# A change to a kernel

A Trainium2 kernel in Tile for eight cores. Each change is traced through the code before it is run; then its result is given, and at the end why.

## The inputs

From the reference program:

~~~python
kernel_name = 'mk_flamingo_gated_d1_seqx_r4_d9bd2f'
~~~

The reference program's inputs, by name, type and shape, before any split over the cores:

~~~text
x: bfloat16 [4, 1024, 256]
ctx_768: bfloat16 [4, 154, 192]
g_xattn: bfloat16 [1]
g_ffn: bfloat16 [1]
L0_xattn_Wq: bfloat16 [256, 1024]
L0_xattn_Wk: bfloat16 [192, 1024]
L0_xattn_Wv: bfloat16 [192, 1024]
L0_xattn_Wo: bfloat16 [1024, 256]
L0_xattn_bo: bfloat16 [256]
L0_ffn_up: bfloat16 [8, 512, 256]
L0_ffn_gate: bfloat16 [8, 512, 256]
L0_ffn_down: bfloat16 [8, 256, 512]
L0_ffn_router: bfloat16 [8, 256]
L0_ffn_w_up_s: bfloat16 [512, 256]
L0_ffn_w_gate_s: bfloat16 [512, 256]
L0_ffn_w_down_s: bfloat16 [256, 512]
~~~

## The kernel

This version passes the check below.

~~~python
import concourse.bass as bass
from concourse import mybir
from concourse.libnrt import PhysicalAddress, get_dma_mask_from_physical, logical_to_physical_core_id
from concourse.masks import make_identity
F32 = mybir.dt.float32
F16 = mybir.dt.float16
BF = mybir.dt.bfloat16
I32 = mybir.dt.int32
ACT = mybir.ActivationFunctionType
ALU = mybir.AluOpType
AX = mybir.AxisListType
EN = mybir.EngineType
PSUM = bass.MemoryType.PSUM
B4 = ("core_a", "core_b")
ALL = ("core_a", "core_b", "hbm")
NS = 1024
def input_shard_spec():
    return {
        "x": (B4, "hbm", None),
        "ctx_768": (B4, None, None),
        "L0_ffn_up": (ALL, None, None),
        "L0_ffn_gate": (ALL, None, None),
        "L0_ffn_down": (ALL, None, None),
        "L0_ffn_w_up_s": (ALL, None),
        "L0_ffn_w_gate_s": (ALL, None),
        "L0_ffn_w_down_s": (ALL, None),
    }
def send_mask(src, dst, node):
    return get_dma_mask_from_physical(logical_to_physical_core_id(src, node), logical_to_physical_core_id(dst, node))
def kernel(tc, ins, outs):
    with tc.manual_schedule(engines={EN.PE, EN.DVE, EN.Activation}):
        _body(tc, ins, outs)
def _body(tc, ins, outs):
    nc = tc.nc
    out = outs[0]
    mm = nc.tensor.matmul
    act = nc.scalar.activation
    V = nc.vector
    groups = [list(range(8))]
    sk = dict(skip_group_check=True)
    with (
        tc.tile_pool(name="cst", bufs=1) as cst,
        tc.tile_pool(name="wrk", bufs=2) as wrk,
        tc.tile_pool(name="acc", bufs=1, space=PSUM) as accp,
        tc.tile_pool(name="ps", bufs=6, space=PSUM) as psp,
    ):
        def PS(shape, dt=F32):
            return psp.tile(shape, dt, name="p1")
        att_cm = tc.tile_pool(name="att", bufs=1)
        att = att_cm.__enter__()
        xt = cst.tile([128, 4, 256], BF, name="xt")
        xsrc = ins["x"][0].rearrange("(p t) d -> p t d", t=4)
        nc.sync.dma_start(out=xt[:, 0:2, :], in_=xsrc[:, 0:2, :])
        nc.scalar.dma_start(out=xt[:, 2:4, :], in_=xsrc[:, 2:4, :])
        cm = att.tile([77, 2, 192], BF, name="cm")
        nc.sync.dma_start(out=cm[:], in_=ins["ctx_768"][0].rearrange("(p a) d -> p a d", a=2))
        wk = att.tile([96, 2, 1024], BF, name="wk")
        nc.scalar.dma_start(out=wk[:], in_=ins["L0_xattn_Wk"].rearrange("(k p) n -> p k n", p=96))
        wq = att.tile([128, 2, 1024], BF, name="wq")
        nc.sync.dma_start(out=wq[:], in_=ins["L0_xattn_Wq"].rearrange("(k p) n -> p k n", p=128))
        gld = att.tile([128, 4, 256], BF, name="gld")
        uld = att.tile([128, 4, 256], BF, name="uld")
        dld = att.tile([128, 2, 512], BF, name="dld")
        sgl = att.tile([64, 256], BF, name="sgl")
        sul = att.tile([64, 256], BF, name="sul")
        sdl = att.tile([32, 512], BF, name="sdl")
        wv = att.tile([96, 2, 1024], BF, name="wv")
        nc.sync.dma_start(out=gld[:], in_=ins["L0_ffn_gate"][0].rearrange("(m p) c -> p m c", p=128))
        nc.sync.dma_start(out=uld[:], in_=ins["L0_ffn_up"][0].rearrange("(m p) c -> p m c", p=128))
        nc.sync.dma_start(out=sgl[:], in_=ins["L0_ffn_w_gate_s"][:, :])
        nc.sync.dma_start(out=sul[:], in_=ins["L0_ffn_w_up_s"][:, :])
        nc.sync.dma_start(out=sdl[:], in_=ins["L0_ffn_w_down_s"][:, :])
        nc.sync.dma_start(out=wv[:], in_=ins["L0_xattn_Wv"].rearrange("(k p) n -> p k n", p=96))
        nc.sync.dma_start(out=dld[:], in_=ins["L0_ffn_down"][0].rearrange("(m p) c -> p m c", p=128))
        wo = att.tile([128, 8, 256], BF, name="wo")
        nc.sync.dma_start(out=wo[:], in_=ins["L0_xattn_Wo"].rearrange("(k p) n -> p k n", p=128))
        rt = att.tile([8, 256], BF, name="rt")
        gx = cst.tile([128, 1], BF, name="gx")
        gf = cst.tile([128, 1], BF, name="gf")
        bo = att.tile([1, 256], BF, name="bo")
        nc.scalar.preload_act_table_set("natural_log_exp_and_others")
        eps = cst.tile([128, 1], F32, name="eps")
        V.memset(eps[:], 1e-5)
        warm = att.tile([128, 512], BF, name="warm")
        V.memset(warm[:], 0.0)
        idb = cst.tile([128, 128], BF, name="idb")
        make_identity(nc, idb[:])
        nc.gpsimd.dma_start(out=rt[:], in_=ins["L0_ffn_router"][:, :])
        nc.gpsimd.dma_start(out=gx[:], in_=ins["g_xattn"][:].unsqueeze(0).partition_broadcast(128))
        nc.gpsimd.dma_start(out=gf[:], in_=ins["g_ffn"][:].unsqueeze(0).partition_broadcast(128))
        nc.gpsimd.dma_start(out=bo[:], in_=ins["L0_xattn_bo"][:].unsqueeze(0))
        idh = cst.tile([128, 128], F16, name="idh")
        KR = att.tile([128, 8, 128], F16, name="KR")
        nc.gpsimd.memset(KR[:], 0.0)
        Vm = att.tile([128, 16, 65], F16, name="Vm")
        Vr = att.tile([128, 16, 65], F16, name="Vr")
        nc.gpsimd.memset(Vm[:, :, 64:65], 1.0)
        nc.gpsimd.memset(Vr[:], 0.0)
        for q in range(4):
            nc.gpsimd.memset(Vr[32 * q:32 * q + 26, q::4, 64:65], 1.0)
        def iota_f(shape, pattern, nm, dt=F32, base=0, mult=0):
            t = cst.tile(shape, dt, name=nm)
            nc.gpsimd.iota(t[:], pattern=pattern, base=base, channel_multiplier=mult,
                           allow_small_or_imprecise_dtypes=True)
            return t
        slot_i = iota_f([128, NS], [[1, NS]], "slot_i", F16)
        part_i = iota_f([128, 8], [[128, 8]], "part_i", mult=1)
        wgt_e = iota_f([128, 4, 8], [[0, 4], [-1, 8]], "wgt_e", base=8)
        thr = iota_f([128, 8, 7], [[0, 8], [64, 7]], "thr", base=64)
        doff = iota_f([128, 8], [[-64, 8]], "doff", base=448)
        blk_i = iota_f([1, 8, 8], [[1, 8], [0, 8]], "blk_i")
        e64 = iota_f([1, 32], [[0, 4], [64, 8]], "e64", F16)
        upper = cst.tile([128, 128], F16, name="upper")
        ones = cst.tile([128, 128], F16, name="ones")
        below = cst.tile([128, 8, 8], F32, name="below")
        nc.gpsimd.memset(ones[:], 1.0)
        nc.gpsimd.memset(below[:], 1.0)
        nc.gpsimd.affine_select(out=upper[:], in_=ones[:], pattern=[[1, 128]], compare_op=ALU.is_gt, fill=0.0,
                                base=0, channel_multiplier=-1)
        nc.gpsimd.affine_select(out=below[:], in_=below[:], pattern=[[1, 8], [-1, 8]], compare_op=ALU.is_gt, fill=0.0,
                                base=0, channel_multiplier=0)
        wps = PS([128, 512])
        def heat(n):
            for i in range(n):
                mm(wps[:], warm[:, 0:128], warm[:], start=True, stop=True)
        heat(7)
        def tanh_g(g, nm):
            e = cst.tile([128, 1], F32, name=nm + "e")
            act(e[:], g[:], ACT.Exp, scale=2.0)
            V.tensor_scalar(e[:], e[:], 1.0, None, op0=ALU.add)
            r = cst.tile([128, 1], F32, name=nm + "r")
            V.reciprocal(r[:], e[:])
            t = cst.tile([128, 1], F32, name=nm)
            V.tensor_scalar(t[:], r[:], -2.0, 1.0, op0=ALU.mult, op1=ALU.add)
            return t
        def ln_half(src, dst, h, nm):
            mv = cst.tile([128, 2, 2], F32, name="%smv%d" % (nm, h))
            for i in range(2):
                st = wrk.tile([128, 6], F32, name=nm + "st")
                V.bn_stats(st[:], src[:, 2 * h + i, :])
                V.bn_aggr(mv[:, i, :], st[:])
            ln = cst.tile([128, 2], F32, name="%sln%d" % (nm, h))
            act(ln[:], mv[:, :, 1], ACT.Ln, bias=eps[:])
            rs = cst.tile([128, 2], F32, name="%srs%d" % (nm, h))
            act(rs[:], ln[:], ACT.Exp, scale=-0.5)
            return mv, rs
        def ln_apply(src, dst, h, mv, rs):
            for i in range(2):
                V.tensor_scalar(dst[:, 2 * h + i, :], src[:, 2 * h + i, :], mv[:, i, 0:1], rs[:, i:i + 1],
                                op0=ALU.subtract, op1=ALU.mult)
        xln = att.tile([128, 4, 256], F16, name="xln")
        st1 = [ln_half(xt, xln, 0, "l1")]
        V.tensor_copy(idh[:], idb[:])
        st1.append(ln_half(xt, xln, 1, "l1"))
        for h in range(2):
            ln_apply(xt, xln, h, *st1[h])
        cT = att.tile([96, 2, 154], BF, name="cT")
        for k in range(2):
            p = PS([96, 2, 78], BF)
            for a in range(2):
                nc.tensor.transpose(p[:, a, 0:77], cm[:, a, 96 * k:96 * k + 96], idb[0:77, 0:77])
            nc.scalar.copy(cT[:, k, :].rearrange("p (a j) -> p a j", a=2), p[:, :, 0:77])
        heat(3)
        KT = att.tile([128, 8, 128], F16, name="KT")
        xT = att.tile([128, 2, 512], F16, name="xT")
        pr = PS([128, 8, 26])
        def K(n):
            p = PS([128, 4, 128])
            for i in range(4):
                m = 4 * n + i
                for k in range(2):
                    w = wk[:, k, 128 * m:128 * m + 128]
                    mm(p[:, i, :], w, cT[:, k, 0:128], start=(i == 0 and k == 0), stop=k == 1, **sk)
                    mm(pr[:, m, :], w, cT[:, k, 128:154], start=(m == 0 and k == 0), stop=k == 1, **sk)
            nc.scalar.copy(KT[:, 4 * n:4 * n + 4, :], p[:])
        K(0)
        for k in range(2):
            p = PS([128, 512], F16)
            for t in range(4):
                nc.tensor.transpose(p[:, t * 128:(t + 1) * 128], xln[:, t, k * 128:(k + 1) * 128], idh[:])
            (V.tensor_copy if k == 0 else nc.scalar.copy)(xT[:, k, :], p[:])
        K(1)
        for hb in range(2):
            d = KR[64 * hb:64 * hb + 64, :, :]
            d = bass.AP(d.tensor, d.offset + 32 * hb, [list(d.ap[0]), [256, 4], [192, 2], [1, 26]])
            V.tensor_copy(d, pr[64 * hb:64 * hb + 64, :, :].rearrange("p (a i) j -> p a i j", i=2))
        QT = att.tile([128, 8, 512], F16, name="QT")
        O = att.tile([128, 4, 1024], F16, name="O")
        OT = att.tile([128, 8, 512], F16, name="OT")
        rcp = att.tile([128, 16, 4], F32, name="rcp")
        PT = {}
        x2p = accp.tile([128, 4, 256], F32, name="x2p")
        def Q(m):
            p = PS([128, 512])
            for k in range(2):
                mm(p[:], wq[:, k, 128 * m:128 * m + 128], xT[:, k, :], start=k == 0, stop=k == 1)
            (nc.scalar.copy if m in (1, 3) else V.tensor_copy)(QT[:, m, :], p[:])
        def Sr(g):
            p = PS([128, 512])
            for i in range(2):
                mm(p[:], KR[:, 2 * g + i, :], QT[:, 2 * g + i, :], start=i == 0, stop=i == 1)
            t = wrk.tile([128, 512], BF, name="PTr")
            act(t[:], p[:], ACT.Exp, scale=0.125)
            PT[g] = [t]
        def Sm(m):
            g, i = m // 2, m % 2
            ps = [PS([128, 512]) for j in range(2)]
            for j in range(2):
                mm(ps[j][:], KT[64 * j:64 * j + 64, m, :], QT[64 * j:64 * j + 64, m, :], start=True, stop=True)
            for j in range(2):
                t = wrk.tile([128, 512], BF, name="PTm%d" % (2 * i + j))
                act(t[:], ps[j][:], ACT.Exp, scale=0.125)
                PT[g].append(t)
        def av_one(g, t, rem, mains, r):
            p = PS([128, 4, 65])
            mm(p[:], rem, Vr[:, 4 * g:4 * g + 4, :], start=True, stop=False, **sk)
            for j in range(4):
                mm(p[:, j, :], mains[j], Vm[:, 4 * g + j, :], start=False, stop=j == 3, **sk)
            V.reciprocal(r, p[:, :, 64])
            V.tensor_tensor(O[:, t, 256 * g:256 * g + 256].rearrange("p (h d) -> p h d", d=64), p[:, :, 0:64],
                            r.unsqueeze(2).broadcast_to([128, 4, 64]), op=ALU.mult)
        def AV(g, t):
            ts = slice(128 * t, 128 * t + 128)
            av_one(g, t, PT[g][0][:, ts], [PT[g][1 + j][:, ts] for j in range(4)], rcp[:, 4 * g + t, :])
        def T(m):
            p = PS([128, 512], F16)
            for t in range(4):
                nc.tensor.transpose(p[:, 128 * t:128 * t + 128], O[:, t, 128 * m:128 * m + 128], idh[:])
            (V.tensor_copy if m == 7 else nc.scalar.copy)(OT[:, m, :], p[:])
        def Xin():
            for t in range(4):
                mm(x2p[:, t, :], idb[:], xt[:, t, :], start=t % 2 == 0, stop=False, **sk)
                mm(x2p[:, t, :], ones[0:1, :], bos[:], start=False, stop=False, **sk)
        def Wo(g):
            for t in range(4):
                for m in (2 * g, 2 * g + 1):
                    mm(x2p[:, t, :], OT[:, m, 128 * t:128 * t + 128], wos[:, m, :], start=False, stop=m == 7, **sk)
        def Vproj():
            for n in range(2):
                p = PS([128, 512])
                for k in range(2):
                    mm(p[:], cT[:, k, 0:128], wv[:, k, 512 * n:512 * n + 512], start=k == 0, stop=k == 1)
                (nc.scalar.copy if n == 0 else V.tensor_copy)(
                    Vm[:, 8 * n:8 * n + 8, 0:64], p[:].rearrange("p (h d) -> p h d", d=64))
            p = PS([128, 4, 64])
            wvh = wv[:].rearrange("p k (g q d) -> p k g q d", q=4, d=64)
            for k in range(2):
                for q in range(4):
                    mm(p[32 * q:32 * q + 26, :, :], cT[:, k, 128:154], wvh[:, k, :, q, :], start=k == 0, stop=k == 1,
                       **sk)
            for q in range(4):
                V.tensor_copy(Vr[32 * q:32 * q + 26, q::4, 0:64], p[32 * q:32 * q + 26, :, :])
        mineA = att.tile([128, 2432], BF, name="mineA")
        mineB = att.tile([128, 1024], BF, name="mineB")
        wA = cst.tile([128, 8, 2432], BF, name="wA")
        wB = cst.tile([128, 8, 1024], BF, name="wB")
        res = cst.tile([128, 1024], BF, name="res")
        def trGU(j):
            w = (gld, uld)[j]
            for k in range(2):
                p = PS([128, 512], BF)
                for m in range(4):
                    nc.tensor.transpose(p[:, 128 * m:128 * m + 128], w[:, m, 128 * k:128 * k + 128], idb[:])
                o = (2 * j + k) * 512
                (V.tensor_copy if k else nc.scalar.copy)(mineA[:, o:o + 512], p[:])
        def trS():
            p = PS([128, 384], BF)
            for j, w in enumerate((sgl, sul)):
                for k in range(2):
                    nc.tensor.transpose(p[:, (2 * j + k) * 64:(2 * j + k) * 64 + 64], w[:, 128 * k:128 * k + 128],
                                        idb[0:64, 0:64])
            for k in range(4):
                nc.tensor.transpose(p[:, 256 + 32 * k:288 + 32 * k], sdl[:, 128 * k:128 * k + 128], idb[0:32, 0:32])
            V.tensor_copy(mineA[:, 2048:2432], p[:])
        def trD():
            for hp in range(2):
                p = PS([128, 512], BF)
                for k in range(2):
                    for c in range(2):
                        nc.tensor.transpose(p[:, (2 * k + c) * 128:(2 * k + c) * 128 + 128],
                                            dld[:, c, 128 * (2 * hp + k):128 * (2 * hp + k) + 128], idb[:])
                (V.tensor_copy if hp else nc.scalar.copy)(mineB[:, 512 * hp:512 * hp + 512], p[:])
        Q(0)
        Q(1)
        trGU(0)
        Sr(0)
        Sm(0)
        trGU(1)
        Sm(1)
        trS()
        Q(2)
        Q(3)
        Vproj()
        trD()
        with tc.collective(replica_groups=groups, shared_outs=[wA[:], wB[:]], sems=2) as cc:
            i0 = cc.remote_dma_broadcast_einops(wA[:], mineA[:], remote_sem=cc.sems[0], repeat="R p f -> S p R f")
            i1 = cc.remote_dma_broadcast_einops(wB[:], mineB[:], remote_sem=cc.sems[1], repeat="R p f -> S p R f")
            cc.wait_inc(cc.sems[0], i0, acquire=[wA[:]])
            cc.wait_inc(cc.sems[1], i1, acquire=[wB[:]])
        wS = cst.tile([128, 4, 512], BF, name="wS")
        nc.gpsimd.tensor_copy(wS[:].rearrange("p a (r f) -> p a r f", f=64),
                              wA[:, :, 2048:2304].rearrange("p r (a f) -> p a r f", a=4))
        tgx = tanh_g(gx, "tgx")
        tgf = tanh_g(gf, "tgf")
        wos = att.tile([128, 8, 256], F16, name="wos")
        V.tensor_scalar(wos[:], wo[:], tgx[:], None, op0=ALU.mult)
        bos = att.tile([1, 256], F16, name="bos")
        nc.gpsimd.tensor_scalar(bos[:], bo[:], tgx[0:1, :], None, op0=ALU.mult)
        rT = cst.tile([128, 2, 8], BF, name="rT")
        p = PS([128, 2, 8], BF)
        for k in range(2):
            nc.tensor.transpose(p[:, k, :], rt[:, 128 * k:128 * k + 128], idb[0:8, 0:8])
        V.tensor_copy(rT[:], p[:])
        for g in range(4):
            if g < 3:
                Sr(g + 1)
            if g:
                T(2 * g - 2)
            AV(g, 0)
            if g < 3:
                Sm(2 * g + 2)
            if g:
                T(2 * g - 1)
            AV(g, 1)
            if g < 2:
                Q(2 * g + 4)
            if g < 3:
                Sm(2 * g + 3)
            AV(g, 2)
            if g < 2:
                Q(2 * g + 5)
            AV(g, 3)
            if g == 0:
                Xin()
            else:
                Wo(g - 1)
        good = att.tile([128, 64], F32, name="good")
        V.tensor_scalar(good[:], rcp[:].rearrange("p a b -> p (a b)"), 1e30, None, op0=ALU.is_lt)
        goodh = att.tile([128, 64], F16, name="goodh")
        V.scalar_tensor_tensor(goodh[:], rcp[:].rearrange("p a b -> p (a b)"), 1e-30, good[:], op0=ALU.is_gt,
                               op1=ALU.mult)
        p = PS([1, 64])
        mm(p[:], ones[:, 0:1], goodh[:], start=True, stop=True)
        ngood = cst.tile([1, 1], F32, name="ngood")
        V.tensor_reduce(ngood[:], p[:], axis=AX.X, op=ALU.add)
        badi = cst.tile([1, 1], I32, name="badi")
        V.tensor_scalar(badi[:], ngood[:], 8191.5, None, op0=ALU.is_lt)
        _, bad = nc.values_load_multi_w_load_instructions(
            badi[0:1, 0:1], engines=[EN.PE, EN.DVE, EN.Activation], min_val=0, max_val=1,
            skip_runtime_bounds_check_because="result of a comparison")
        Prz = att.tile([128, 128], BF, name="Prz")
        nc.gpsimd.memset(Prz[:], 0.0)
        T(6)
        T(7)
        Wo(3)
        with tc.If(bad[0] > 0, preferred_fallthrough_block=False):
            for g in range(4):
                sPTm = wrk.tile([128, 4, 512], BF, name="sPTm")
                sPTr = wrk.tile([128, 512], BF, name="sPTr")
                for t in range(4):
                    ts = slice(128 * t, 128 * t + 128)
                    pm = [PS([128, 2, 128]) for j in range(2)]
                    pr = PS([128, 2, 2, 32])
                    for i in range(2):
                        m = 2 * g + i
                        for j in range(2):
                            r = slice(64 * j, 64 * j + 64)
                            mm(pm[j][:, i, :], QT[r, m, ts], KT[r, m, :], start=i == 0, stop=True, **sk)
                        mm(pr[:, i, :, :], QT[:, m, ts], KR[:, m, 64 * i:64 * i + 64], start=i == 0, stop=True, **sk)
                    mx1 = wrk.tile([128, 2, 2], F32, name="smx1")
                    for j in range(2):
                        V.tensor_reduce(mx1[:, :, j], pm[j][:], axis=AX.X, op=ALU.max)
                    mx2 = wrk.tile([128, 2, 2], F32, name="smx2")
                    V.tensor_reduce(mx2[:], pr[:, :, :, 0:26], axis=AX.X, op=ALU.max)
                    V.tensor_tensor(mx1[:], mx1[:], mx2[:], op=ALU.max)
                    d = wrk.tile([128, 2, 2, 154], F32, name="sd")
                    for j in range(2):
                        V.tensor_tensor(d[:, :, j, 0:128], pm[j][:], mx1[:, :, j].unsqueeze(2).broadcast_to([128, 2, 128]),
                                        op=ALU.subtract)
                    V.tensor_tensor(d[:, :, :, 128:154], pr[:, :, :, 0:26],
                                    mx1[:].unsqueeze(3).broadcast_to([128, 2, 2, 26]), op=ALU.subtract)
                    act(d[:], d[:], ACT.Exp, scale=0.125)
                    sm = wrk.tile([128, 2, 2], F32, name="ssm")
                    V.tensor_reduce(sm[:], d[:], axis=AX.X, op=ALU.add)
                    V.reciprocal(sm[:], sm[:])
                    Pm = wrk.tile([128, 2, 2, 128], BF, name="sPm")
                    V.tensor_tensor(Pm[:], d[:, :, :, 0:128], sm[:].unsqueeze(3).broadcast_to([128, 2, 2, 128]),
                                    op=ALU.mult)
                    V.tensor_tensor(Prz[:].rearrange("p (i j c) -> p i j c", i=2, j=2)[:, :, :, 0:26],
                                    d[:, :, :, 128:154], sm[:].unsqueeze(3).broadcast_to([128, 2, 2, 26]), op=ALU.mult)
                    p = PS([128, 4, 128], BF)
                    for q in range(4):
                        nc.tensor.transpose(p[:, q, :], Pm[:, q // 2, q % 2, :], idb[:])
                    V.tensor_copy(sPTm[:, :, ts], p[:])
                    p = PS([128, 128], BF)
                    nc.tensor.transpose(p[:], Prz[:], idb[:])
                    V.tensor_copy(sPTr[:, ts], p[:])
                for i in range(2):
                    p = PS([128, 512])
                    for j in range(2):
                        h = 4 * g + 2 * i + j
                        mm(p[64 * j:64 * j + 64, :], Vr[:, h, 0:64], sPTr[:], start=True, stop=False, **sk)
                        mm(p[64 * j:64 * j + 64, :], Vm[:, h, 0:64], sPTm[:, 2 * i + j, :], start=False, stop=True, **sk)
                    V.tensor_copy(OT[:, 2 * g + i, :], p[:])
            Xin()
            for g in range(4):
                Wo(g)
        xl2 = cst.tile([128, 4, 256], F16, name="xl2")
        x2T = cst.tile([128, 2, 512], F16, name="x2T")
        st2 = [ln_half(x2p, xl2, h, "l2") for h in range(2)]
        for h in range(2):
            ln_apply(x2p, xl2, h, *st2[h])
        dum = cst.tile([128, 2], F32, name="dum")
        act(dum[:], st2[1][1][:], ACT.Silu)
        att_cm.__exit__(None, None, None)
        ffn_cm = tc.tile_pool(name="ffn", bufs=1, reuse_waits="tile")
        ffn = ffn_cm.__enter__()
        og = ffn.tile([128, 8, 1024], BF, name="og")
        lg = PS([128, 4, 8])
        hS = ffn.tile([128, 4, 512], BF, name="hS")
        def tr2(h):
            p = PS([128, 2, 256], F16)
            for k in range(2):
                for i in range(2):
                    nc.tensor.transpose(p[:, k, 128 * i:128 * i + 128], xl2[:, 2 * h + i, 128 * k:128 * k + 128], idh[:])
            (nc.scalar.copy if h == 0 else V.tensor_copy)(x2T[:, :, 256 * h:256 * h + 256], p[:])
        def logits(h):
            for t in (2 * h, 2 * h + 1):
                for k in range(2):
                    mm(lg[:, t, :], x2T[:, k, 128 * t:128 * t + 128], rT[:, k, :], start=(t == 0 and k == 0),
                       stop=k == 1, **sk)
        def shared_ug(h, m):
            p = PS([128, 2, 256])
            for j in range(2):
                for k in range(2):
                    mm(p[:, j, :], wS[:, 2 * j + k, 128 * m:128 * m + 128], x2T[:, k, 256 * h:256 * h + 256],
                       start=(j == 0 and k == 0), stop=k == 1, **sk)
            sg = wrk.tile([128, 256], BF, name="sgs")
            act(sg[:], p[:, 0, :], ACT.Silu)
            su = wrk.tile([128, 256], F32, name="sus")
            act(su[:], p[:, 1, :], ACT.Copy, scale=tgf[:])
            nc.gpsimd.tensor_tensor(hS[:, m, 256 * h:256 * h + 256], sg[:], su[:], op=ALU.mult)
        tr2(0)
        shared_ug(0, 0)
        logits(0)
        shared_ug(0, 1)
        tr2(1)
        shared_ug(0, 2)
        logits(1)
        shared_ug(0, 3)
        shared_ug(1, 0)
        mx = cst.tile([128, 4], F32, name="mx")
        V.tensor_reduce(mx[:], lg[:], axis=AX.X, op=ALU.max)
        key = cst.tile([128, 4, 8], F32, name="key")
        V.tensor_tensor(key[:], lg[:], mx[:].unsqueeze(2).broadcast_to([128, 4, 8]), op=ALU.is_equal)
        V.tensor_tensor(key[:], key[:], wgt_e[:], op=ALU.mult)
        km = cst.tile([128, 4], F32, name="km")
        V.tensor_reduce(km[:], key[:], axis=AX.X, op=ALU.max)
        oh = cst.tile([128, 4, 8], F16, name="oh")
        V.tensor_tensor(oh[:], wgt_e[:], km[:].unsqueeze(2).broadcast_to([128, 4, 8]), op=ALU.is_equal)
        rk = PS([128, 3, 32])
        ohf = oh[:].rearrange("p t e -> p (t e)")
        mm(rk[:, 0, :], upper[:], ohf, start=True, stop=False, **sk)
        mm(rk[:, 1, :], upper[:], ohf, start=False, stop=False, **sk)
        mm(rk[:, 1, :], ones[0:1, :], e64[:], start=False, stop=False, **sk)
        for t in range(4):
            mm(rk[:, 2, 0:8], ones[:], oh[:, t, :], start=False, stop=t == 3, **sk)
        for a in range(2):
            for t in range(3):
                for u in range(t + 1, 4):
                    mm(rk[:, a, 8 * u:8 * u + 8], ones[:], oh[:, t, :], start=False, stop=False, **sk)
        gt = cst.tile([128, 8, 7], F32, name="gt")
        V.tensor_tensor(gt[:], rk[:, 2, 0:8].unsqueeze(2).broadcast_to([128, 8, 7]), thr[:], op=ALU.is_gt)
        nblk = cst.tile([128, 8], F32, name="nblk")
        V.tensor_reduce(nblk[:], gt[:], axis=AX.X, op=ALU.add)
        bm = cst.tile([128, 8, 8], F32, name="bm")
        V.tensor_tensor(bm[:], below[:], nblk[:].unsqueeze(1).broadcast_to([128, 8, 8]), op=ALU.mult)
        base = cst.tile([128, 8], F32, name="base")
        V.tensor_reduce(base[:], bm[:], axis=AX.X, op=ALU.add)
        dadd = cst.tile([128, 8], F32, name="dadd")
        V.scalar_tensor_tensor(dadd[:], base[:], 64.0, doff[:], op0=ALU.mult, op1=ALU.add)
        ps4 = cst.tile([128, 4, 8], F32, name="ps4")
        V.scalar_tensor_tensor(ps4[:], rk[:, 0, :].rearrange("p (t e) -> p t e", e=8), 64.0,
                               dadd[:].unsqueeze(1).broadcast_to([128, 4, 8]), op0=ALU.is_ge, op1=ALU.mult)
        V.tensor_tensor(ps4[:], ps4[:], rk[:, 1, :].rearrange("p (t e) -> p t e", e=8), op=ALU.add)
        V.tensor_tensor(ps4[:], ps4[:], oh[:], op=ALU.mult)
        pos = cst.tile([128, 4], F32, name="pos")
        V.tensor_reduce(pos[:], ps4[:], axis=AX.X, op=ALU.add)
        perm = ffn.tile([128, 4, NS], F16, name="perm")
        for t in range(4):
            V.tensor_scalar(perm[:, t, 0:512], slot_i[:, 0:512], pos[:, t:t + 1], None, op0=ALU.is_equal)
        end = cst.tile([1, 8], F32, name="end")
        V.tensor_tensor(end[:], base[0:1, :], nblk[0:1, :], op=ALU.add)
        le = cst.tile([1, 8, 8], F32, name="le")
        V.tensor_tensor(le[:], end[:].unsqueeze(1).broadcast_to([1, 8, 8]), blk_i[:], op=ALU.is_le)
        eid = cst.tile([1, 8], F32, name="eid")
        V.tensor_reduce(eid[:], le[:], axis=AX.X, op=ALU.add)
        reg = cst.tile([1, 9], I32, name="reg")
        V.tensor_scalar(reg[:, 0:8], eid[:], 7.0, None, op0=ALU.min)
        V.tensor_copy(reg[:, 8:9], end[:, 7:8])
        dg = ffn.tile([128, 4, 128], F16, name="dg")
        for t in range(4):
            V.tensor_scalar(dg[:, t, :], idh[:], pos[:, t:t + 1], None, op0=ALU.mult)
        for t in range(4):
            V.tensor_scalar(perm[:, t, 512:1024], slot_i[:, 512:1024], pos[:, t:t + 1], None, op0=ALU.is_equal)
        _, eids = nc.values_load_multi_w_load_instructions(
            reg[0:1, 0:8], engines=[EN.SP, EN.Pool], min_val=0, max_val=7,
            skip_runtime_bounds_check_because="clamped to 0..7 when computed")
        wX = ffn.tile([128, 6, 3072], BF, name="wX")
        def copy_weights(c, eng):
            f = nc.gpsimd.tensor_copy if eng == 0 else nc.sync.dma_start
            f(wX[:, c % 6:c % 6 + 1, 0:2048], wA[:, bass.ds(eids[c], 1), 0:2048])
            f(wX[:, c % 6:c % 6 + 1, 2048:3072], wB[:, bass.ds(eids[c], 1), :])
        for c in range(6):
            copy_weights(c, c % 3)
        for m in range(1, 4):
            shared_ug(1, m)
        xs = ffn.tile([128, 2, NS], F16, name="xs")
        ys = ffn.tile([128, 8, 256], BF, name="ys")
        posr = ffn.tile([128, 512], F16, name="posr")
        permT = ffn.tile([128, 8, 512], BF, name="permT")
        def gather(a, b):
            for k in range(2):
                p = PS([128, b - a])
                for t in range(4):
                    mm(p[:], xl2[:, t, 128 * k:128 * k + 128], perm[:, t, a:b], start=t == 0, stop=t == 3)
                (nc.scalar.copy if k == 0 or a == 0 else V.tensor_copy)(xs[:, k, a:b], p[:])
        def pair_ug(s, w1):
            hs = []
            for i in range(2):
                c = 128 * s + 64 * i
                p = PS([128, 2, 4, 64])
                for j in range(2):
                    for m in range(4):
                        for k in range(2):
                            mm(p[:, j, m, :], w1(i, (2 * j + k) * 512 + 128 * m), xs[:, k, c:c + 64],
                               start=(j == 0 and m == 0 and k == 0), stop=k == 1, **sk)
                sg = wrk.tile([128, 4, 64], BF, name="sg%d" % i)
                act(sg[:], p[:, 0], ACT.Silu)
                hT = wrk.tile([128, 4, 64], BF, name="hT%d" % i)
                V.tensor_tensor(hT[:], sg[:], p[:, 1], op=ALU.mult)
                hs.append(hT)
            return hs
        def pair_down(s, hs, w2):
            p = PS([128, 256])
            for k in range(4):
                for i in range(2):
                    mm(p[64 * i:64 * i + 64, :], hs[i][:, k, :], w2(i, 256 * k), start=k == 0, stop=k == 3, **sk)
            if s % 2:
                V.tensor_scalar(ys[:, s, :], p[:], tgf[:], None, op0=ALU.mult)
            else:
                act(ys[:, s, :], p[:], ACT.Copy, scale=tgf[:])
        def w1(s):
            if s < 4:
                return lambda i, o: wA[:, 2 * s + i, o:o + 128]
            return lambda i, o: wX[:, (2 * s + i - 8) % 6, o:o + 128]
        def w2(s):
            if s < 4:
                return lambda i, o: wB[:, 2 * s + i, o:o + 256]
            return lambda i, o: wX[:, (2 * s + i - 8) % 6, 2048 + o:2048 + o + 256]
        def scatter(s, t):
            mm(x2p[:, t, :], permT[:, s, 128 * t:128 * t + 128], ys[:, s, :], start=False, stop=False, **sk)
        gather(0, 512)
        p = PS([128, 512])
        mm(p[:], ones[:], dg[:].rearrange("p t f -> p (t f)"), start=True, stop=True)
        nc.scalar.copy(posr[:], p[:])
        for s in range(8):
            V.tensor_scalar(permT[:, s, :], posr[:], part_i[:, s:s + 1], None, op0=ALU.is_equal)
        _, nbs = nc.values_load_multi_w_load_instructions(
            reg[0:1, 8:9], engines=[EN.PE, EN.DVE, EN.Activation, EN.SP], min_val=0, max_val=7,
            skip_runtime_bounds_check_because="at most 7 blocks of 64 beyond the first of 512 tokens")
        hs = {}
        hs[0] = pair_ug(0, w1(0))
        for t in range(4):
            for k in range(4):
                mm(x2p[:, t, :], hS[:, k, 128 * t:128 * t + 128], wA[:, :, 2304 + 32 * k:2336 + 32 * k],
                   start=False, stop=False, **sk)
        for s in range(1, 7):
            if s == 2:
                gather(512, 896)
            hs[s] = pair_ug(s, w1(s))
            pair_down(s - 1, hs[s - 1], w2(s - 1))
            if s >= 2:
                for t in range(4):
                    scatter(s - 2, t)
        for t in range(4):
            scatter(5, t)
        with tc.If(nbs[0] > 6, preferred_fallthrough_block=False):
            copy_weights(6, 1)
            copy_weights(7, 1)
            gather(896, 1024)
            hs[7] = pair_ug(7, w1(7))
            pair_down(7, hs[7], w2(7))
            for t in range(4):
                scatter(7, t)
        pair_down(6, hs[6], w2(6))
        for t in range(4):
            scatter(6, t)
            if t % 2:
                V.tensor_copy(res[:, 256 * t:256 * t + 256], x2p[:, t, :])
            else:
                nc.scalar.copy(res[:, 256 * t:256 * t + 256], x2p[:, t, :])
        of = out[:, :, :].flatten().rearrange("(r p f) -> p r f", r=8, p=128)
        with tc.collective(replica_groups=groups, shared_outs=[og[:]], sems=1) as cc:
            for arm in tc.SwitchCoreId([EN.Pool], n=128):
                rank = arm.logical % 8
                if rank == 0:
                    cc.wait_entry_barrier(synchronizes=[og[:]])
                    total = 0
                    for r in range(1, 8):
                        total += bin(send_mask(arm.logical + r, arm.logical, arm.node_id_4)).count("1")
                    cc.wait_inc(cc.sems[0], total, acquire=[og[:]])
                else:
                    to = PhysicalAddress.from_phys(logical_to_physical_core_id(arm.logical - rank, arm.node_id_4),
                                                   node_id=arm.node_id_4)
                    cc.remote_dma(og[:, rank, :], res[:], remote_sem=cc.sems[0], pid=to.pnc, routing_id=to.rid,
                                  dma_engine_mask=send_mask(arm.logical, arm.logical - rank, arm.node_id_4))
        pid = nc.sync.partition_id()
        with tc.If(pid < 1):
            nc.sync.dma_start(out=of[:, 0, :], in_=res[:])
            for r in (1, 3, 5):
                n = 2 if r < 5 else 3
                nc.sync.dma_start(out=of[:, r:r + n, :], in_=og[:, r:r + n, :])
        ffn_cm.__exit__(None, None, None)
~~~

## The check

Each version is built for the chip and then run in the instruction-level simulator with its race detector on. The run must end, and the outputs must be finite and agree with the reference within bounds. A version can fail by a data race, a semaphore race, a deadlock, NaN or inf, wrong values, a read of memory that it has not written, or a refusal by the build. The simulator fills memory that was never written with NaN and refuses most reads of bytes that still belong to an earlier tile. Tile gives a tile its slot at its first write; tiles of one tag take their slots in the order in which the code first writes them, while other ready work may be reordered; a deadlock over slots is found when the kernel is built. The race detector takes semaphore waits and drains, with what follows from them, as order. Queue order serves between TensorE's matmuls and transposes, except in the row-tile case below; on another engine it does not order a compute instruction's write after an earlier compute instruction's read, whatever the distance. It also counts as data races, when nothing orders them, two engines on one PSUM bank and 32-partition quadrant, reads included; two matmuls from different row tiles of one tiling mode into one bank and quadrant; and two Pool instructions in which different Q7 cores both read or both write the same 16 partitions, the cores being counted from each operand's start partition. A wait on an engine's compute instruction covers its earlier compute instructions. Most reads of SBUF or PSUM bytes last written under another tensor's name are refused, padding included.

## Change 1, to the kernel above

~~~diff
--- before.py
+++ after.py
@@ -119,8 +119,8 @@
                                 base=0, channel_multiplier=-1)
         nc.gpsimd.affine_select(out=below[:], in_=below[:], pattern=[[1, 8], [-1, 8]], compare_op=ALU.is_gt, fill=0.0,
                                 base=0, channel_multiplier=0)
-        wps = PS([128, 512])
         def heat(n):
+            wps = PS([128, 512])
             for i in range(n):
                 mm(wps[:], warm[:, 0:128], warm[:], start=True, stop=True)
         heat(7)
@@ -133,12 +133,13 @@
             t = cst.tile([128, 1], F32, name=nm)
             V.tensor_scalar(t[:], r[:], -2.0, 1.0, op0=ALU.mult, op1=ALU.add)
             return t
-        def ln_half(src, dst, h, nm):
+        def ln_stats(src, h, nm):
             mv = cst.tile([128, 2, 2], F32, name="%smv%d" % (nm, h))
+            sts = [wrk.tile([128, 6], F32, name="%sst%d" % (nm, i)) for i in range(2)]
             for i in range(2):
-                st = wrk.tile([128, 6], F32, name=nm + "st")
-                V.bn_stats(st[:], src[:, 2 * h + i, :])
-                V.bn_aggr(mv[:, i, :], st[:])
+                V.bn_stats(sts[i][:], src(2 * h + i))
+            for i in range(2):
+                V.bn_aggr(mv[:, i, :], sts[i][:])
             ln = cst.tile([128, 2], F32, name="%sln%d" % (nm, h))
             act(ln[:], mv[:, :, 1], ACT.Ln, bias=eps[:])
             rs = cst.tile([128, 2], F32, name="%srs%d" % (nm, h))
@@ -146,14 +147,19 @@
             return mv, rs
         def ln_apply(src, dst, h, mv, rs):
             for i in range(2):
-                V.tensor_scalar(dst[:, 2 * h + i, :], src[:, 2 * h + i, :], mv[:, i, 0:1], rs[:, i:i + 1],
+                V.tensor_scalar(dst[:, 2 * h + i, :], src(2 * h + i), mv[:, i, 0:1], rs[:, i:i + 1],
                                 op0=ALU.subtract, op1=ALU.mult)
+        def ln_apply2(src, dst, h, mv, rs):
+            nmr = cst.tile([128, 1], F32, name="nmr%d" % h)
+            V.scalar_tensor_tensor(nmr[:], mv[:, 1, 0:1], -1.0, rs[:, 1:2], op0=ALU.mult, op1=ALU.mult)
+            V.tensor_scalar(dst[:, 2 * h, :], src(2 * h), mv[:, 0, 0:1], rs[:, 0:1], op0=ALU.subtract, op1=ALU.mult)
+            act(dst[:, 2 * h + 1, :], src(2 * h + 1), ACT.Identity, scale=rs[:, 1:2], bias=nmr[:])
         xln = att.tile([128, 4, 256], F16, name="xln")
-        st1 = [ln_half(xt, xln, 0, "l1")]
+        st1 = [ln_stats(lambda t: xt[:, t, :], 0, "l1")]
         V.tensor_copy(idh[:], idb[:])
-        st1.append(ln_half(xt, xln, 1, "l1"))
+        st1.append(ln_stats(lambda t: xt[:, t, :], 1, "l1"))
         for h in range(2):
-            ln_apply(xt, xln, h, *st1[h])
+            ln_apply(lambda t: xt[:, t, :], xln, h, *st1[h])
         cT = att.tile([96, 2, 154], BF, name="cT")
         for k in range(2):
             p = PS([96, 2, 78], BF)
@@ -189,7 +195,9 @@
         OT = att.tile([128, 8, 512], F16, name="OT")
         rcp = att.tile([128, 16, 4], F32, name="rcp")
         PT = {}
-        x2p = accp.tile([128, 4, 256], F32, name="x2p")
+        x2p = [accp.tile([128, 2, 256], F32, name="x2p%d" % h) for h in range(2)]
+        def X2(t):
+            return x2p[t // 2][:, t % 2, :]
         def Q(m):
             p = PS([128, 512])
             for k in range(2):
@@ -229,12 +237,12 @@
             (V.tensor_copy if m == 7 else nc.scalar.copy)(OT[:, m, :], p[:])
         def Xin():
             for t in range(4):
-                mm(x2p[:, t, :], idb[:], xt[:, t, :], start=t % 2 == 0, stop=False, **sk)
-                mm(x2p[:, t, :], ones[0:1, :], bos[:], start=False, stop=False, **sk)
+                mm(X2(t), idb[:], xt[:, t, :], start=t % 2 == 0, stop=False, **sk)
+                mm(X2(t), ones[0:1, :], bos[:], start=False, stop=False, **sk)
         def Wo(g):
             for t in range(4):
                 for m in (2 * g, 2 * g + 1):
-                    mm(x2p[:, t, :], OT[:, m, 128 * t:128 * t + 128], wos[:, m, :], start=False, stop=m == 7, **sk)
+                    mm(X2(t), OT[:, m, 128 * t:128 * t + 128], wos[:, m, :], start=False, stop=m == 7, **sk)
         def Vproj():
             for n in range(2):
                 p = PS([128, 512])
@@ -346,7 +354,7 @@
         badi = cst.tile([1, 1], I32, name="badi")
         V.tensor_scalar(badi[:], ngood[:], 8191.5, None, op0=ALU.is_lt)
         _, bad = nc.values_load_multi_w_load_instructions(
-            badi[0:1, 0:1], engines=[EN.PE, EN.DVE, EN.Activation], min_val=0, max_val=1,
+            badi[0:1, 0:1], engines=[EN.PE, EN.DVE, EN.Activation, EN.Pool, EN.SP], min_val=0, max_val=1,
             skip_runtime_bounds_check_because="result of a comparison")
         Prz = att.tile([128, 128], BF, name="Prz")
         nc.gpsimd.memset(Prz[:], 0.0)
@@ -354,36 +362,36 @@
         T(7)
         Wo(3)
         with tc.If(bad[0] > 0, preferred_fallthrough_block=False):
-            for g in range(4):
-                sPTm = wrk.tile([128, 4, 512], BF, name="sPTm")
-                sPTr = wrk.tile([128, 512], BF, name="sPTr")
+            Kb = att.tile([128, 2, 2, 154], F16, name="Kb")
+            Qg = att.tile([128, 2, 512], F16, name="Qg")
+            Vg = att.tile([128, 2, 4, 64], F16, name="Vg")
+            V.memset(Kb[:], 0.0)
+            with tc.For_i(0, 4) as gi:
+                V.tensor_copy(Qg[:], QT[:, bass.ds(gi * 2, 2), :])
+                for i in range(2):
+                    for j in range(2):
+                        r, c = slice(64 * j, 64 * j + 64), 64 * i + 32 * j
+                        V.tensor_copy(Kb[r, i:i + 1, j, 0:128], KT[r, bass.ds(gi * 2 + i, 1), :])
+                        V.tensor_copy(Kb[r, i:i + 1, j, 128:154], KR[r, bass.ds(gi * 2 + i, 1), c:c + 26])
+                V.tensor_copy(Vg[:, 0, :, :], Vm[:, bass.ds(gi * 4, 4), 0:64])
+                V.tensor_copy(Vg[:, 1, :, :], Vr[:, bass.ds(gi * 4, 4), 0:64])
+                sPTm = att.tile([128, 4, 512], BF, name="sPTm")
+                sPTr = att.tile([128, 512], BF, name="sPTr")
                 for t in range(4):
                     ts = slice(128 * t, 128 * t + 128)
-                    pm = [PS([128, 2, 128]) for j in range(2)]
-                    pr = PS([128, 2, 2, 32])
+                    d = att.tile([128, 2, 2, 154], F32, name="sd")
+                    mx1 = wrk.tile([128, 2, 2], F32, name="smx1")
                     for i in range(2):
-                        m = 2 * g + i
-                        for j in range(2):
-                            r = slice(64 * j, 64 * j + 64)
-                            mm(pm[j][:, i, :], QT[r, m, ts], KT[r, m, :], start=i == 0, stop=True, **sk)
-                        mm(pr[:, i, :, :], QT[:, m, ts], KR[:, m, 64 * i:64 * i + 64], start=i == 0, stop=True, **sk)
-                    mx1 = wrk.tile([128, 2, 2], F32, name="smx1")
-                    for j in range(2):
-                        V.tensor_reduce(mx1[:, :, j], pm[j][:], axis=AX.X, op=ALU.max)
-                    mx2 = wrk.tile([128, 2, 2], F32, name="smx2")
-                    V.tensor_reduce(mx2[:], pr[:, :, :, 0:26], axis=AX.X, op=ALU.max)
-                    V.tensor_tensor(mx1[:], mx1[:], mx2[:], op=ALU.max)
-                    d = wrk.tile([128, 2, 2, 154], F32, name="sd")
-                    for j in range(2):
-                        V.tensor_tensor(d[:, :, j, 0:128], pm[j][:], mx1[:, :, j].unsqueeze(2).broadcast_to([128, 2, 128]),
+                        ps = PS([128, 2, 154])
+                        mm(ps[:], Qg[:, i, ts], Kb[:, i, :, :], start=True, stop=True)
+                        V.tensor_reduce(mx1[:, i, :], ps[:], axis=AX.X, op=ALU.max)
+                        V.tensor_tensor(d[:, i, :, :], ps[:], mx1[:, i, :].unsqueeze(2).broadcast_to([128, 2, 154]),
                                         op=ALU.subtract)
-                    V.tensor_tensor(d[:, :, :, 128:154], pr[:, :, :, 0:26],
-                                    mx1[:].unsqueeze(3).broadcast_to([128, 2, 2, 26]), op=ALU.subtract)
                     act(d[:], d[:], ACT.Exp, scale=0.125)
                     sm = wrk.tile([128, 2, 2], F32, name="ssm")
                     V.tensor_reduce(sm[:], d[:], axis=AX.X, op=ALU.add)
                     V.reciprocal(sm[:], sm[:])
-                    Pm = wrk.tile([128, 2, 2, 128], BF, name="sPm")
+                    Pm = att.tile([128, 2, 2, 128], BF, name="sPm")
                     V.tensor_tensor(Pm[:], d[:, :, :, 0:128], sm[:].unsqueeze(3).broadcast_to([128, 2, 2, 128]),
                                     op=ALU.mult)
                     V.tensor_tensor(Prz[:].rearrange("p (i j c) -> p i j c", i=2, j=2)[:, :, :, 0:26],
@@ -398,18 +406,19 @@
                 for i in range(2):
                     p = PS([128, 512])
                     for j in range(2):
-                        h = 4 * g + 2 * i + j
-                        mm(p[64 * j:64 * j + 64, :], Vr[:, h, 0:64], sPTr[:], start=True, stop=False, **sk)
-                        mm(p[64 * j:64 * j + 64, :], Vm[:, h, 0:64], sPTm[:, 2 * i + j, :], start=False, stop=True, **sk)
-                    V.tensor_copy(OT[:, 2 * g + i, :], p[:])
+                        h = 2 * i + j
+                        mm(p[64 * j:64 * j + 64, :], Vg[:, 1, h, :], sPTr[:], start=True, stop=False, **sk)
+                        mm(p[64 * j:64 * j + 64, :], Vg[:, 0, h, :], sPTm[:, h, :], start=False, stop=True, **sk)
+                    V.tensor_copy(OT[:, bass.ds(gi * 2 + i, 1), :].rearrange("p a f -> p (a f)"), p[:])
             Xin()
             for g in range(4):
                 Wo(g)
         xl2 = cst.tile([128, 4, 256], F16, name="xl2")
         x2T = cst.tile([128, 2, 512], F16, name="x2T")
-        st2 = [ln_half(x2p, xl2, h, "l2") for h in range(2)]
+        heat(5)
+        st2 = [ln_stats(X2, h, "l2") for h in range(2)]
         for h in range(2):
-            ln_apply(x2p, xl2, h, *st2[h])
+            ln_apply2(X2, xl2, h, *st2[h])
         dum = cst.tile([128, 2], F32, name="dum")
         act(dum[:], st2[1][1][:], ACT.Silu)
         att_cm.__exit__(None, None, None)
@@ -423,7 +432,7 @@
             for k in range(2):
                 for i in range(2):
                     nc.tensor.transpose(p[:, k, 128 * i:128 * i + 128], xl2[:, 2 * h + i, 128 * k:128 * k + 128], idh[:])
-            (nc.scalar.copy if h == 0 else V.tensor_copy)(x2T[:, :, 256 * h:256 * h + 256], p[:])
+            V.tensor_copy(x2T[:, :, 256 * h:256 * h + 256], p[:])
         def logits(h):
             for t in (2 * h, 2 * h + 1):
                 for k in range(2):
@@ -452,8 +461,9 @@
         mx = cst.tile([128, 4], F32, name="mx")
         V.tensor_reduce(mx[:], lg[:], axis=AX.X, op=ALU.max)
         key = cst.tile([128, 4, 8], F32, name="key")
-        V.tensor_tensor(key[:], lg[:], mx[:].unsqueeze(2).broadcast_to([128, 4, 8]), op=ALU.is_equal)
-        V.tensor_tensor(key[:], key[:], wgt_e[:], op=ALU.mult)
+        for t in range(4):
+            V.scalar_tensor_tensor(key[:, t, :], lg[:, t, :], mx[:, t:t + 1], wgt_e[:, t, :], op0=ALU.is_equal,
+                                   op1=ALU.mult)
         km = cst.tile([128, 4], F32, name="km")
         V.tensor_reduce(km[:], key[:], axis=AX.X, op=ALU.max)
         oh = cst.tile([128, 4, 8], F16, name="oh")
@@ -471,21 +481,26 @@
                     mm(rk[:, a, 8 * u:8 * u + 8], ones[:], oh[:, t, :], start=False, stop=False, **sk)
         gt = cst.tile([128, 8, 7], F32, name="gt")
         V.tensor_tensor(gt[:], rk[:, 2, 0:8].unsqueeze(2).broadcast_to([128, 8, 7]), thr[:], op=ALU.is_gt)
+        rk0 = rk[:, 0, :].rearrange("p (t e) -> p t e", e=8)
+        rk1 = rk[:, 1, :].rearrange("p (t e) -> p t e", e=8)
+        gm = cst.tile([128, 4, 8], F32, name="gm")
+        V.scalar_tensor_tensor(gm[:], rk0, 64.0, oh[:], op0=ALU.is_ge, op1=ALU.mult)
         nblk = cst.tile([128, 8], F32, name="nblk")
         V.tensor_reduce(nblk[:], gt[:], axis=AX.X, op=ALU.add)
+        p1 = cst.tile([128, 4, 8], F32, name="pp1")
+        V.tensor_tensor(p1[:], oh[:], rk1, op=ALU.mult)
         bm = cst.tile([128, 8, 8], F32, name="bm")
         V.tensor_tensor(bm[:], below[:], nblk[:].unsqueeze(1).broadcast_to([128, 8, 8]), op=ALU.mult)
+        p2 = cst.tile([128, 4, 8], F32, name="pp2")
+        V.tensor_tensor(p2[:], gm[:], doff[:].unsqueeze(1).broadcast_to([128, 4, 8]), op=ALU.mult)
         base = cst.tile([128, 8], F32, name="base")
         V.tensor_reduce(base[:], bm[:], axis=AX.X, op=ALU.add)
-        dadd = cst.tile([128, 8], F32, name="dadd")
-        V.scalar_tensor_tensor(dadd[:], base[:], 64.0, doff[:], op0=ALU.mult, op1=ALU.add)
-        ps4 = cst.tile([128, 4, 8], F32, name="ps4")
-        V.scalar_tensor_tensor(ps4[:], rk[:, 0, :].rearrange("p (t e) -> p t e", e=8), 64.0,
-                               dadd[:].unsqueeze(1).broadcast_to([128, 4, 8]), op0=ALU.is_ge, op1=ALU.mult)
-        V.tensor_tensor(ps4[:], ps4[:], rk[:, 1, :].rearrange("p (t e) -> p t e", e=8), op=ALU.add)
-        V.tensor_tensor(ps4[:], ps4[:], oh[:], op=ALU.mult)
+        V.tensor_tensor(p1[:], p1[:], p2[:], op=ALU.add)
+        p3 = cst.tile([128, 4, 8], F32, name="pp3")
+        V.tensor_tensor(p3[:], gm[:], base[:].unsqueeze(1).broadcast_to([128, 4, 8]), op=ALU.mult)
+        V.scalar_tensor_tensor(p3[:], p3[:], 64.0, p1[:], op0=ALU.mult, op1=ALU.add)
         pos = cst.tile([128, 4], F32, name="pos")
-        V.tensor_reduce(pos[:], ps4[:], axis=AX.X, op=ALU.add)
+        V.tensor_reduce(pos[:], p3[:], axis=AX.X, op=ALU.add)
         perm = ffn.tile([128, 4, NS], F16, name="perm")
         for t in range(4):
             V.tensor_scalar(perm[:, t, 0:512], slot_i[:, 0:512], pos[:, t:t + 1], None, op0=ALU.is_equal)
@@ -559,7 +574,7 @@
                 return lambda i, o: wB[:, 2 * s + i, o:o + 256]
             return lambda i, o: wX[:, (2 * s + i - 8) % 6, 2048 + o:2048 + o + 256]
         def scatter(s, t):
-            mm(x2p[:, t, :], permT[:, s, 128 * t:128 * t + 128], ys[:, s, :], start=False, stop=False, **sk)
+            mm(X2(t), permT[:, s, 128 * t:128 * t + 128], ys[:, s, :], start=False, stop=False, **sk)
         gather(0, 512)
         p = PS([128, 512])
         mm(p[:], ones[:], dg[:].rearrange("p t f -> p (t f)"), start=True, stop=True)
@@ -569,22 +584,12 @@
         _, nbs = nc.values_load_multi_w_load_instructions(
             reg[0:1, 8:9], engines=[EN.PE, EN.DVE, EN.Activation, EN.SP], min_val=0, max_val=7,
             skip_runtime_bounds_check_because="at most 7 blocks of 64 beyond the first of 512 tokens")
-        hs = {}
-        hs[0] = pair_ug(0, w1(0))
-        for t in range(4):
-            for k in range(4):
-                mm(x2p[:, t, :], hS[:, k, 128 * t:128 * t + 128], wA[:, :, 2304 + 32 * k:2336 + 32 * k],
-                   start=False, stop=False, **sk)
+        hs = {0: pair_ug(0, w1(0))}
         for s in range(1, 7):
             if s == 2:
                 gather(512, 896)
             hs[s] = pair_ug(s, w1(s))
             pair_down(s - 1, hs[s - 1], w2(s - 1))
-            if s >= 2:
-                for t in range(4):
-                    scatter(s - 2, t)
-        for t in range(4):
-            scatter(5, t)
         with tc.If(nbs[0] > 6, preferred_fallthrough_block=False):
             copy_weights(6, 1)
             copy_weights(7, 1)
@@ -594,14 +599,17 @@
             for t in range(4):
                 scatter(7, t)
         pair_down(6, hs[6], w2(6))
-        for t in range(4):
-            scatter(6, t)
-            if t % 2:
-                V.tensor_copy(res[:, 256 * t:256 * t + 256], x2p[:, t, :])
-            else:
-                nc.scalar.copy(res[:, 256 * t:256 * t + 256], x2p[:, t, :])
-        of = out[:, :, :].flatten().rearrange("(r p f) -> p r f", r=8, p=128)
-        with tc.collective(replica_groups=groups, shared_outs=[og[:]], sems=1) as cc:
+        order = (0, 2, 1, 3)
+        for t in order:
+            for k in range(4):
+                mm(X2(t), hS[:, k, 128 * t:128 * t + 128], wA[:, :, 2304 + 32 * k:2336 + 32 * k],
+                   start=False, stop=False, **sk)
+            for s in range(7):
+                scatter(s, t)
+            (V.tensor_copy if t < 2 else nc.scalar.copy)(res[:, 256 * t:256 * t + 256], X2(t))
+        of = out[:, :, :].flatten().rearrange("(r p t f) -> p r t f", r=8, p=128, t=4)
+        ogt = og[:].rearrange("p r (t f) -> p r t f", t=4)
+        with tc.collective(replica_groups=groups, shared_outs=[og[:]], sems=4) as cc:
             for arm in tc.SwitchCoreId([EN.Pool], n=128):
                 rank = arm.logical % 8
                 if rank == 0:
@@ -609,16 +617,19 @@
                     total = 0
                     for r in range(1, 8):
                         total += bin(send_mask(arm.logical + r, arm.logical, arm.node_id_4)).count("1")
-                    cc.wait_inc(cc.sems[0], total, acquire=[og[:]])
+                    for t in order:
+                        cc.wait_inc(cc.sems[t], total, acquire=[ogt[:, :, t, :]])
                 else:
                     to = PhysicalAddress.from_phys(logical_to_physical_core_id(arm.logical - rank, arm.node_id_4),
                                                    node_id=arm.node_id_4)
-                    cc.remote_dma(og[:, rank, :], res[:], remote_sem=cc.sems[0], pid=to.pnc, routing_id=to.rid,
-                                  dma_engine_mask=send_mask(arm.logical, arm.logical - rank, arm.node_id_4))
+                    for t in order:
+                        cc.remote_dma(ogt[:, rank, t, :], res[:, 256 * t:256 * t + 256], remote_sem=cc.sems[t],
+                                      pid=to.pnc, routing_id=to.rid,
+                                      dma_engine_mask=send_mask(arm.logical, arm.logical - rank, arm.node_id_4))
         pid = nc.sync.partition_id()
         with tc.If(pid < 1):
-            nc.sync.dma_start(out=of[:, 0, :], in_=res[:])
-            for r in (1, 3, 5):
-                n = 2 if r < 5 else 3
-                nc.sync.dma_start(out=of[:, r:r + n, :], in_=og[:, r:r + n, :])
+            for t in order:
+                nc.sync.dma_start(out=of[:, 0, t, :], in_=res[:, 256 * t:256 * t + 256])
+            for t in order:
+                nc.sync.dma_start(out=of[:, 1:8, t, :], in_=ogt[:, 1:8, t, :])
         ffn_cm.__exit__(None, None, None)
~~~

### Trace

1. Hunks in order.
- `heat` takes its own `wps` tile (tag p1, 6 PSUM slots) on each call.
- `ln_half` becomes `ln_stats`, with two `st` tiles and a `src` callable. `ln_apply` takes a callable, and `ln_apply2` is new (DVE, ACT, `nmr%d`).
- `x2p` becomes two tiles of `[128, 2, 256]` F32, reached through `X2(t)`.
- `Xin`, `Wo` and `scatter` are re-indexed through `X2`.
- `bad` is also loaded on Pool and SP.
- The slow path becomes `For_i(0, 4)` with `Kb`, `Qg`, `Vg`. Four tags (`sPTm`, `sPTr`, `sd`, `sPm`) move from `wrk` to `att`.
- `heat(5)` is added before the second norm, and the `tr2` copies go to DVE.
- `key` is built per `t`, and `pos` through `gm`, `p1`, `p2`, `p3`.
- The shared-down matmuls and scatters 0..6 move to the tail, in `order`.
- The gather to core 0 uses four semaphores and four column blocks.

2. PSUM space. Each `x2p` tile holds 2*256*4 = 2048 bytes, one bank. Names `x2p0` and `x2p1` take two banks of `accp`, and `ps` keeps six, so the sum is 8. The old single tile was 4096 bytes, also two banks.

3. Can `heat` starve the p1 slots? `heat(7)` writes one slot that nothing reads, so its release depends only on its matmuls. At `heat(3)` a new slot is taken, while the two `cT` tiles drain through `nc.scalar.copy`. `heat(5)` comes after `Wo(3)` and the `If`, with no p1 tile left to a later reader. It reads `warm`, filled by `V.memset(warm[:], 0.0)` and live until `att_cm.__exit__`, which follows. No slot cycle arises.

4. `ln_stats`, h=0: `bn_stats` writes `sts[0]` and `sts[1]`, and each `bn_aggr` reads its own. Names `l1st0`, `l1st1`, `l2st0`, `l2st1` are separate tags with two slots each. With `X2`, `src(2*h+i)` gives bank h, half i, for h=0 tiles 0 and 1, for h=1 tiles 2 and 3. The values match the old ones.

5. `ln_apply2`: `nmr = mv[:,1,0]*-1*rs[:,1]`, then Identity gives `x*rs - mean*rs`, the same affine. Operand legality: the DVE op has two SBUF inputs, both starting at partition 0. The ACT op reads fp32 PSUM and writes F16 SBUF, with `[128,1]` fp32 scale and bias. The Trainium skill lists identity among the cheap functions kept in every table set, so the active set has it.

6. Do DVE and ACT meet in one bank? `V.tensor_scalar(dst[:, 2 * h, :], src(2 * h), ...)` and `act(dst[:, 2 * h + 1, :], src(2 * h + 1), ...)` both read tile `x2p{h}`. The skill's PSUM page counts even two reads as a collision. Both accesses are on one tile, however, and Tile serializes same-bank pairs of different engines within a tensor. ACT order is Ln0, Exp0, Ln1, Exp1, Identity0, Identity1. Identity0 needs `nmr0`, which needs Exp0, and DVE needs nothing from Identity0 before its h=1 work. Acyclic.

7. Does the split disturb accumulation bits? `Xin` has `start=t % 2 == 0`: t=0 opens bank 0, t=1 writes there without start, t=2 opens bank 1, t=3 follows. No later matmul into `x2p` has start, and heat's `start=True` lands in a p1 bank.

8. The slow path is a branch on `bad[0] > 0`. A loop needs every engine, and `engines=[... EN.Pool, EN.SP]` provides the value on all five.
- gi=0, i=1, j=1: c = 64+32 = 96. KR for odd m was written at 192+32*hb in a 256 stride, that is column 64+32 = 96 of m=1. It agrees.
- `Kb` is zeroed once, and only block (64j, j) is rewritten, so `mm(ps[:], Qg[:, i, ts], Kb[:, i, :, :])` gives each head its own 64-row contraction. Its width is 308 fp32, 1232 bytes, under a bank.
- gi=2: `ds(4,2)` of QT and `ds(8,4)` of Vm. gi=3, the last: `ds(6,2)` ends at 8 of 8, `ds(12,4)` at 16 of 16.
- `h = 2*i+j` picks the same head as `4*g+2*i+j`, and Vr's nonzero rows 32*(h%4) match Prz's 32-column groups.
- The `OT` write is `[128, 512]` against `p[:]`.

9. One-slot tags in the loop: `sd` at t=1 is rewritten by DVE after the Prz write of t=0 on DVE. `sPm` waits for four transposes already issued. `sPTm` waits for the last matmuls of the previous trip. Each reader precedes the next writer in program order. The default step of `For_i`, and how releases inside the branch serve `ffn` through `reuse_waits="tile"`, lie outside the printed lines.

10. Space: `att` gains 1232+2048+1024+4096+1024+2464+1024 = 12912 bytes. `wrk` loses two copies of sPTm 4096, sPTr 1024, sd 2464 and sPm 1024, or 17216 bytes. The total does not grow.

11. `key`: lg in PSUM is the only PSUM input, compared with `mx[:, t:t+1]` and multiplied by `wgt_e`. `gm` and `p1` each read one PSUM tensor and `oh` from SBUF. `p3 = 64*gm*base + oh*rk1 + gm*doff` equals the old `oh*(ge*(64*base+doff)+rk1)`. All names are written before being read, and the results are F32.

12. Tail. `ys[:, s, :]` has eight separate rows, so results 0..6 survive until the late scatters. `pair_down(6, ...)` still precedes them. `hS` and `permT` are `ffn` tiles with one instance each. Each t receives four shared matmuls, then s=0..6, with scatter 7 inside the branch earlier. Sum order changes only rounding.

13. Tail banks: t=0 is copied by DVE from bank 0, PE then fills t=2 in bank 1 and ACT copies it. PE's t=1 matmuls enter bank 0, so they must follow the DVE copy of t=0; same tile, so that pair is serialized. Likewise t=3 with ACT.

14. Output layout: `xsrc` is `(p t) d`, and `of` is `(r p t f)` with t=4, f=256. `res[:, 256*t...]` maps to that t. Formerly f=1024 held the same order.

15. Semaphores: sender rank r issues four `remote_dma`, number t on `cc.sems[t]`. Core 0 waits `total` on each of the four, where total sums the mask bits of seven senders. Could increments of one t satisfy another's wait? Each t has its own semaphore, so only the full count of that block meets it. That follows the skill's DMA advice of one semaphore per in-flight slot. Acquires `ogt[:, :, t, :]` over t cover all of og, and `wait_entry_barrier` still comes first.

16. Sender and reader: each `remote_dma` reads a 256-column piece of `res` that its copy has written. Core 0's output DMAs read res by t, then `ogt[:, 1:8, t, :]` after the acquires. Row 0 of og is never read.

17. Weighing. No certain fault was found. The riskiest new access is ACT reading half of an `x2p` bank beside DVE, closed by same-tile bank tracking on `X2`. The remaining doubt is the builder's handling of a loop inside the branch and of partial acquires. The forecast is a pass.

Verdict before the run: it passes the check (chance of passing: 76 in 100).

### Result

The version passed the check.

## Why change 1 passed

A near version deadlocked:

~~~text
concourse.bass_interp.DeadlockException: Deadlock detected!
Tile p1_778 (needed by I-746, BassTileConditionalBlock from kernel.py::364) is waiting for a slot of tag 'p1' (without tag= or offset=, a tile's tag is its name) of pool 'ps' (bufs=6); only 1 of that tag's slots is held (by p1_186), but this control-flow block can't start until as many are free as its body uses.
If the tiles on a line above must be live at the same time, raise bufs= for their tag or give some of them another tag.
Core 0, ins I-934, InstMatmult from kernel.py::125 deadlocked waiting for instruction I-746, BassTileConditionalBlock from kernel.py::364 to start in instruction I-934
[cut]
~~~

From that version to this one:

~~~diff
--- before.py
+++ after.py
@@ -120,6 +120,6 @@
         nc.gpsimd.affine_select(out=below[:], in_=below[:], pattern=[[1, 8], [-1, 8]], compare_op=ALU.is_gt, fill=0.0,
                                 base=0, channel_multiplier=0)
-        wps = PS([128, 512])
         def heat(n):
+            wps = PS([128, 512])
             for i in range(n):
                 mm(wps[:], warm[:, 0:128], warm[:], start=True, stop=True)
@@ -355,5 +355,5 @@
         V.tensor_scalar(badi[:], ngood[:], 8191.5, None, op0=ALU.is_lt)
         _, bad = nc.values_load_multi_w_load_instructions(
-            badi[0:1, 0:1], engines=[EN.PE, EN.DVE, EN.Activation], min_val=0, max_val=1,
+            badi[0:1, 0:1], engines=[EN.PE, EN.DVE, EN.Activation, EN.Pool, EN.SP], min_val=0, max_val=1,
             skip_runtime_bounds_check_because="result of a comparison")
         Prz = att.tile([128, 128], BF, name="Prz")
~~~

The easiest place to break was the PSUM tag p1, with `bufs=6`, around `with tc.If(bad[0] > 0, ...)`. The body creates 16 p1 tiles in the `t` loop (two `ps` and two `p` per trip, four trips) and two more `p`, 18 in all. The message says that with one of six slots held too few are free, so the body needs all six.

In the near version `wps` was made once, before `heat(7)`, and the new `heat(5)` after the `If` still wrote it. That kept one slot held across the block. The message shows the cycle: p1_778, needed by block I-746, waits for a slot; one slot is held, by p1_186; I-934, an InstMatmult in `heat`, waits for I-746. The message does not name the variable, but line 125 is the `mm(wps[:], ...)` of `heat`, and `wps` is the only p1 tile used on both sides of the `If`, so p1_186 is `wps`.

Here `wps = PS([128, 512])` stands inside `heat`. The tile of `heat(3)` ends with its own matmuls, and `heat(5)` takes a fresh slot after the block. Nothing holds p1 over the `If`. The other line that differs, which adds `EN.Pool, EN.SP` to the load of `bad`, touches no p1 tile. In the kernel before the change the single `wps` was harmless because its last use, `heat(3)`, came before the `If`.

The deciding rule, that a control-flow block starts only when as many slots are free as its body uses, comes from the message.

On a chip. No chip run of this version is shown, and a pass in the simulator leaves that open.

The trace in hindsight. The forecast was right. Step 3 decided it: it saw that each call takes its own slot and that no p1 tile is left for a reader past the `If`. It did not state that the block needs all its slots free before starting, so the danger was closed without being named, and step 17 ranked bank sharing first instead.

Step 7 is false: "No later matmul into `x2p` has start". `Xin()` runs again inside the `If`, with start at t=0 and t=2; it reopens both banks and `Wo` rebuilds the sums, so the outcome stands.

Step 9 left `For_i` and the releases inside the branch open, as lying outside the printed lines; the result settles that they build. Step 17's doubt about partial acquires is settled for the check too.

To carry over. When a change adds a use of a pool tile after an `If` or loop whose body uses the same tag, check whether the tile was first written before the block: one held slot can keep the block from starting.
